# A change to a kernel

A Trainium2 kernel in raw Bass for eight cores. Each change is traced through the code before it is run; then its result is given, and at the end why.

## The inputs

From the reference program:

~~~python
kernel_name = 'mk_seq_postln_d1_jaxref_1024_752de4'
def setup_inputs(seed: int = 0):
    np.random.seed(seed)
    _w = jnp.asarray
    def _L0_attn_setup():
        import jax, jax.numpy as jnp
        import numpy as np
        D_MODEL = 1024
        B, S = (4, 4096)
        def _linear_scan(x_scan, a):
            def combine(l, r):
                al, xl = l
                ar, xr = r
                return (al * ar, ar * xl + xr)
            _, h = jax.lax.associative_scan(combine, (a, x_scan), axis=1)
            return h
        key = jax.random.key(seed)
        ks = jax.random.split(key, 4)
        scale = 1.0 / np.sqrt(D_MODEL)
        return {'x': jax.random.normal(ks[0], (B, S, D_MODEL), dtype=jnp.float32), 'Wg': jax.random.normal(ks[1], (D_MODEL, D_MODEL), dtype=jnp.float32) * scale, 'bg': jnp.zeros((D_MODEL,), dtype=jnp.float32), 'Wv': jax.random.normal(ks[2], (D_MODEL, D_MODEL), dtype=jnp.float32) * scale, 'bv': jnp.zeros((D_MODEL,), dtype=jnp.float32), 'Wd': jax.random.normal(ks[3], (D_MODEL, D_MODEL), dtype=jnp.float32) * scale, 'bd': jnp.ones((D_MODEL,), dtype=jnp.float32)}
    _L0_attn_in = _L0_attn_setup()
    def _L0_ffn_setup():
        import jax, jax.numpy as jnp
        import numpy as np
        DIM = 1024
        def _reference_tuple_inner(x, W_r, W_k, W_v, mu_r, mu_k):
            B, T, C = x.shape
            x_prev = jnp.concatenate([jnp.zeros((B, 1, C), x.dtype), x[:, :-1, :]], axis=1)
            xr = mu_r * x + (1.0 - mu_r) * x_prev
            xk = mu_k * x + (1.0 - mu_k) * x_prev
            r = jax.nn.sigmoid(jnp.einsum('btc,dc->btd', xr, W_r))
            k = jnp.einsum('btc,dc->btd', xk, W_k)
            k_act = jnp.square(jax.nn.relu(k))
            out = r * jnp.einsum('btc,dc->btd', k_act, W_v)
            new_state = x[:, -1, :]
            return (out, new_state)
        key = jax.random.key(seed)
        ks = jax.random.split(key, 6)
        B, T, C = (8, 2048, DIM)
        x = jax.random.normal(ks[0], (B, T, C), dtype=jnp.float32)
        s = 1.0 / np.sqrt(C)
        W_r = jax.random.uniform(ks[1], (C, C), jnp.float32, -s, s)
        W_k = jax.random.uniform(ks[2], (C, C), jnp.float32, -s, s)
        W_v = jax.random.uniform(ks[3], (C, C), jnp.float32, -s, s)
        mu_r = jax.random.uniform(ks[4], (C,), jnp.float32)
        mu_k = jax.random.uniform(ks[5], (C,), jnp.float32)
        return {'x': x, 'W_r': W_r, 'W_k': W_k, 'W_v': W_v, 'mu_r': mu_r, 'mu_k': mu_k}
    _L0_ffn_in = _L0_ffn_setup()
    _d = {
        "L0_attn_x": _L0_attn_in["x"],
        "L0_attn_Wg": _L0_attn_in["Wg"],
        "L0_attn_bg": _L0_attn_in["bg"],
        "L0_attn_Wv": _L0_attn_in["Wv"],
        "L0_attn_bv": _L0_attn_in["bv"],
        "L0_attn_Wd": _L0_attn_in["Wd"],
        "L0_attn_bd": _L0_attn_in["bd"],
        "L0_ffn_W_r": _L0_ffn_in["W_r"],
        "L0_ffn_W_k": _L0_ffn_in["W_k"],
        "L0_ffn_W_v": _L0_ffn_in["W_v"],
        "L0_ffn_mu_r": _L0_ffn_in["mu_r"],
        "L0_ffn_mu_k": _L0_ffn_in["mu_k"],
    }
    _x0 = _d["L0_attn_x"]
    _d["L0_attn_x"] = jax.random.normal(jax.random.fold_in(jax.random.key(seed), 1), (8, 4096, 1024), dtype=_x0.dtype)
    del _x0
    return _d
~~~

## The kernel

This version passes the check below. Parts that the changes do not touch are left out, as marked.

~~~python
import contextlib
import numpy as np
import concourse.bass as bass
import concourse.mybir as mybir
from concourse.bass_utils import run_bass_kernel_spmd
F32 = mybir.dt.float32
BF16 = mybir.dt.bfloat16
AF = mybir.ActivationFunctionType
ALU = mybir.AluOpType
D = 1024
NB = 8
T = 8
N = 512
SEQ = T * N
EPS = 1e-5
LAST = T - 1
H = N // 2
UNITS = [(t, k) for t in range(T) for k in range(NB)]
UIDX = {tk: u for u, tk in enumerate(UNITS)}
NU = len(UNITS)
NSLOT = NU + NB * T
END = NSLOT
STAT_AT = {t: 8 * t + 11 for t in range(T)}
STAT_AT.update({T + t: NU + 8 * t + (11 if t < T - 2 else 10) for t in range(T - 1)})
Q_STATS = {s: q for q, s in STAT_AT.items()}
Q_FIRST = {s + 1: q for q, s in STAT_AT.items()}
Q_SECOND = {s + 2: q for q, s in STAT_AT.items()}
Q_THIRD = {s + 3: q for q, s in STAT_AT.items()}
Q_FOURTH = {s + 4: q for q, s in STAT_AT.items()}
SUM_AT = {}
SQ_AT = {}
# ... lines 32 to 35 left out
    at = STAT_AT[t]
# ... lines 37 to 51 left out
MIX_AT = {}
for t in range(1, T):
    for k in range(NB):
        at = (2, 2, 3, 3, 4, 4, 5, 5) if t == 1 else (1, 2, 2, 3, 3, 4, 5, 5)
        MIX_AT.setdefault(NU + 8 * (t - 1) + at[k], []).append((t, k))
W_AT = {20 + 3 * i: (i // 4, i % 4) for i in range(12)}
ZUSE = {t: (t % 2, t // 2 + 1) for t in range(T)}
def build_nc():
    nc = bass.Bass("TRN2", target_bir_lowering=False)
    xt = nc.dram_tensor("xt", [T, 2, 128, 4 * N], F32, kind="ExternalInput").ap()
    wg_d = nc.dram_tensor("wg", [NB, 128, 1024], F32, kind="ExternalInput").ap()
    wv_d = nc.dram_tensor("wv", [NB, 128, 1024], F32, kind="ExternalInput").ap()
    wd_d = nc.dram_tensor("wd", [NB, 128, 1024], F32, kind="ExternalInput").ap()
    wr_d = nc.dram_tensor("wr", [NB, 128, 1024], F32, kind="ExternalInput").ap()
    wk_d = nc.dram_tensor("wk", [NB, 128, 1024], F32, kind="ExternalInput").ap()
    wo_d = nc.dram_tensor("wvf", [NB, 128, 1024], F32, kind="ExternalInput").ap()
    bpk_d = nc.dram_tensor("bpk", [128, 40], F32, kind="ExternalInput").ap()
    yt = nc.dram_tensor("yt", [T, 128, NB * N], F32, kind="ExternalOutput").ap()
    y1d = nc.dram_tensor("y1d", [128, NB * SEQ], F32, kind="Internal").ap()
    y1d3 = y1d.rearrange("p (k n) -> p k n", k=NB)
    es = contextlib.ExitStack()
    with es:
        def sb(name, shape, dt, stack=es):
            return stack.enter_context(nc.sbuf_tensor(name, shape, dt))
# ... lines 76 to 85 left out
        zs = sb("zs", [128, 4 * N], BF16)
        zq = sb("zq", [128, 4 * N], F32)
        acc = sb("acc", [128, 2 * N], F32)
        zqs = sb("zqs", [128, N], BF16)
        var = sb("var", [128, N], F32)
        bpk = sb("bpk_s", [128, 40], F32)
        ones = sb("ones", [128, 128], BF16)
        carry = sb("carry", [128, NB], F32)
        eps = sb("eps", [128, 1], F32)
        part_a = contextlib.ExitStack()
        wgb = sb("wgb", [128, 8192], BF16, part_a)
        wvb = sb("wvb", [128, 8192], BF16, part_a)
        wdb = sb("wdb", [128, 8192], BF16, part_a)
        xres = sb("xres", [128, 4 * N], F32, part_a)
        sg = sb("sg", [128, 2 * N], F32, part_a)
        aa = sb("aa", [128, 2 * N], F32, part_a)
        part_a.close()
        rb = [sb("r0", [128, NB * N], F32), sb("r1", [128, NB * N], F32)]
        kab = [sb("kab0", [128, NB * N], BF16), sb("kab1", [128, NB * N], BF16)]
# ... lines 105 to 107 left out
        bank = [es.enter_context(nc.psum_tensor(f"b{i}", [128, N], F32)) for i in range(6)]
        psm = es.enter_context(nc.psum_tensor("psm", [128, N], F32))
        psq = es.enter_context(nc.psum_tensor("psq", [128, N], F32))
        def sem(name):
            return es.enter_context(nc.semaphore(name))
# ... lines 113 to 121 left out
        s_yo = [[sem(f"y{i}_out{h}") for h in range(2)] for i in range(2)]
        s_trio, s_grp, s_stat = sem("trio"), sem("grp"), sem("stat")
        s_sg, s_tv, s_sd = sem("sg_done"), sem("tv_done"), sem("sd_done")
        s_msq, s_rs, s_zq = sem("msq"), sem("rs"), sem("zq_done")
        s_rl, s_kab, s_r = sem("rl_done"), sem("kab_done"), sem("r_done")
        s_xs, s_scan, s_var, s_sub, s_app = sem("xs"), sem("scan"), sem("var_done"), sem("sub"), sem("app")
        s_myk, s_myr, s_xk, s_xr, s_om = sem("muy_k"), sem("muy_r"), sem("xk_mix"), sem("xr_mix"), sem("om")
        s_aff, s_car, s_z, s_zs, s_res = sem("aff"), sem("car"), sem("z_add"), sem("zs_done"), sem("res_add")
        s_rend, s_zsv, s_end_st, s_end_sq = sem("res_end"), sem("zs_end"), sem("end_stat"), sem("end_msq")
        s_end_var, s_end_ln, s_end_rs = sem("end_var"), sem("end_ln"), sem("end_rs")
        s_end_sub, s_end_app, s_end_out = sem("end_sub"), sem("end_app"), sem("end_out")
        s_omu, s_zero = sem("omu"), sem("y1_zero")
        s_add1, s_add2, s_add3, s_zqs = sem("sq_add1"), sem("sq_add2"), sem("sq_add3"), sem("zqs_done")
        block = es.enter_context(nc.Block())
        zqb = zq[:, :].bitcast(BF16)
        xf = y1a[:, 0:NB * N]
        y1buf = [y1a, z0]
        xk = [xra, xbf[1]]
        xr = [xbf[0], xrb]
        xin = [xbf[0], xbf[1], xra]
        def blk(t, k):
            return t[:, k * N:(k + 1) * N]
        def ring(t, i, n):
            return t[:, (i % n) * N:(i % n + 1) * N]
        def zcols(q, lo, hi):
            if q >= T:
                return rb[(q - T) % 2][:, lo * N:hi * N]
            return (z0, z1)[ZUSE[q][0]][:, lo * N:hi * N]
        def z3(q, h):
            return zcols(q, 4 * h, 4 * h + 4).rearrange("p (k n) -> p k n", k=4)
        def y1now(t, k):
            return y1buf[t % 2][:, k * (N + 1) + 1:(k + 1) * (N + 1)]
        def half1(k, h):
            first = k * (N + 1) + 1 + h * H
            return y1buf[LAST % 2][:, first:first + H]
        def y1prev(t, k):
            return y1buf[t % 2][:, k * (N + 1):k * (N + 1) + N]
        rend = rb[LAST % 2]
        endv = var
        pm = (psm, bank[(24 * LAST + 32) % 6])
        pq = (psq, bank[(24 * LAST + 33) % 6])
        def cols(h):
            return slice(h * H, (h + 1) * H)
        def half(t, k, h):
            return t[:, k * N + h * H:k * N + (h + 1) * H]
        def halves(t, k, n, h):
            return t[:, k * N:(k + n) * N].rearrange("p (k n) -> p k n", k=n)[:, :, h * H:(h + 1) * H]
        def over4(t):
            return bass.AP(t, 0, [[N, 128], [0, 4], [1, H]])
        mean4 = bass.AP(psm, 0, [[N, 128], [0, 4], [1, N]])
        rstd4 = bass.AP(psq, 0, [[N, 128], [0, 4], [1, N]])
        def wt(w, k, kc):
            return w[:, (k * 8 + kc) * 128:(k * 8 + kc + 1) * 128]
        @block.sync
        def _(sp):
            for k in range(NB):
                sp.dma_start(out=blk(xf, k), in_=xt[0, k // 4][:, (k % 4) * N:(k % 4 + 1) * N]).then_inc(s_xf[k], 16)
            sp.dma_start(out=bpk[:, :], in_=bpk_d).then_inc(s_bpk, 16)
            def load_res(u):
                t, k = UNITS[u]
                sp.wait_ge(s_z, u - 3 if u >= 12 else u - 7)
                sp.dma_start(out=ring(xres, u, 4), in_=xt[t, k // 4][:, (k % 4) * N:(k % 4 + 1) * N]).then_inc(s_xres[u % 4], 16)
            def load_y1(t, k):
                b, n = ZUSE[t]
                sp.wait_ge(s_st[b][k // 4], 16 * n)
                if t == 0:
                    sp.wait_ge(s_zero, 1)
                    sp.dma_start(out=y1now(0, k), in_=y1d3[:, k, 0:N]).then_inc(s_y1[k], 16)
                    return
                b, n = ZUSE[t - 1]
                sp.wait_ge(s_st[b][k // 4], 16 * n)
                if t == 1:
                    sp.wait_ge(s_st[0][0], 16 * ZUSE[6][1])
                    sp.wait_ge(s_st[0][1], 16 * ZUSE[6][1])
                else:
                    sp.wait_ge(s_res, 8 * (t - 2) + k + 1)
                sp.dma_start(out=y1buf[t % 2][:, k * (N + 1):(k + 1) * (N + 1)],
                             in_=y1d3[:, k, t * N - 1:(t + 1) * N]).then_inc(s_y1[k], 16)
            def store(q, h):
                sp.wait_ge(s_app, 2 * q + h + 1)
                if q < T:
                    sp.dma_start(out=y1d3[:, 4 * h:4 * h + 4, q * N:(q + 1) * N],
                                 in_=z3(q, h)).then_inc(s_st[ZUSE[q][0]][h], 16)
                else:
                    sp.dma_start(out=yt[q - T][:, 4 * h * N:(4 * h + 4) * N],
                                 in_=zcols(q, 4 * h, 4 * h + 4)).then_inc(s_yo[(q - T) % 2][h], 16)
            for s in range(END):
                if 8 <= s + 3 < NU:
                    load_res(s + 3)
                if s in Q_THIRD:
                    store(Q_THIRD[s], 0)
                if s in Q_FOURTH:
                    store(Q_FOURTH[s], 1)
                if s == 44:
                    for k in range(NB):
                        load_y1(0, k)
                if s == NU - 1:
                    for k in range(NB):
                        load_y1(1, k)
                if s >= NU + 7:
                    t, j = (s - NU - 7) // 8 + 2, (s - NU - 7) % 8
                    if t < T and j < 3:
                        for k in ((0, 1), (2, 3, 4), (5, 6, 7))[j]:
                            load_y1(t, k)
            yl = yt[LAST].rearrange("p (k n) -> p k n", k=NB)
            for h in range(2):
                for j in range(2):
                    sp.wait_ge(s_end_app, 2 * h + j + 1)
                    sp.dma_start(out=yl[:, 4 * j:4 * j + 4, cols(h)],
                                 in_=halves(rend, 4 * j, 4, h)).then_inc(s_end_out, 16)
            for i in range(2):
                for h in range(2):
                    sp.wait_ge(s_yo[i][h], 16 * (T // 2 - i))
            sp.wait_ge(s_end_out, 64)
        @block.gpsimd
        def _(g):
            def load_x(t, h):
                if t >= 3:
                    last = UIDX[(t - 3, NB - 1)]
                    g.wait_ge(s_trio, 3 * last + 3)
                g.dma_start(out=xin[t % 3][:, 4 * h * N:(4 * h + 4) * N], in_=xt[t, h]).then_inc(s_xbf[t % 3], 16)
            def load_wa(k):
                cols = slice(k * 1024, (k + 1) * 1024)
                g.dma_start(out=wgb[:, cols], in_=wg_d[k]).then_inc(s_wa[k][0], 16)
                g.dma_start(out=wvb[:, cols], in_=wv_d[k]).then_inc(s_wa[k][1], 16)
                g.dma_start(out=wdb[:, cols], in_=wd_d[k]).then_inc(s_wa[k][2], 16)
            load_wa(0)
            g.wait_ge(s_xf[4], 16)
            for k in range(1, 4):
                load_wa(k)
            def affine(u):
                g.wait_ge(s_sd, u + 1)
                g.tensor_scalar(out=ring(aa, u, 2), in0=ring(aa, u, 2), scalar1=0.998, scalar2=0.001,
                                op0=ALU.mult, op1=ALU.add).then_inc(s_aff, 1)
            def z_add(u):
                t, k = UNITS[u]
                g.wait_ge(s_scan, u + 1)
                zb = zcols(t, k, k + 1)
                g.tensor_copy(out=carry[:, k:k + 1], in_=zb[:, N - 1:N]).then_inc(s_car, 1)
                g.wait_ge(s_car, u + 1)
                if t == 0:
                    residual = blk(xf, k)
                else:
                    g.wait_ge(s_xres[u % 4], 16 * (u // 4 - 1))
                    residual = ring(xres, u, 4)
                g.tensor_tensor(out=zb, in0=zb, in1=residual, op=ALU.add).then_inc(s_z, 1)
            def pair_sum(q, k):
                if q < T:
                    g.wait_ge(s_z, UIDX[(q, 4 + k)] + 1)
                else:
                    g.wait_ge(s_res, 8 * (q - T) + 4 + k + 1)
                if q >= 1:
                    g.wait_ge(s_stat, q)
                g.tensor_tensor(out=blk(zs, k), in0=zcols(q, k, k + 1), in1=zcols(q, 4 + k, 5 + k),
                                op=ALU.add).then_inc(s_zs, 1)
            def res_add(t, k):
                g.wait_ge(s_om, 8 * t + k + 1)
                zb = blk(rb[t % 2], k)
                g.tensor_tensor(out=zb, in0=zb, in1=y1now(t, k), op=ALU.add).then_inc(s_res, 1)
            for s in range(END):
                if s < NU:
# ... lines 283 to 298 left out
                if s == 12:
                    g.wait_ge(s_z, 8)
                    g.memset(bass.AP(y1a, 0, [[NB * (N + 1), 128], [N + 1, NB]]), 0.0).then_inc(s_zero, 1)
                if s in W_AT:
                    of, c = W_AT[s]
                    cols_c = slice(c * 2048, (c + 1) * 2048)
                    if of == 0:
                        g.dma_start(out=wrb[:, cols_c].rearrange("p (k n) -> p k n", k=2), in_=wr_d[2 * c:2 * c + 2].rearrange("k p n -> p k n")).then_inc(s_wr, 16)
                    elif of == 1:
                        g.dma_start(out=wob[:, cols_c].rearrange("p (k n) -> p k n", k=2), in_=wo_d[2 * c:2 * c + 2].rearrange("k p n -> p k n")).then_inc(s_wo, 16)
                    else:
                        g.dma_start(out=wkb[:, cols_c].rearrange("p (k n) -> p k n", k=2), in_=wk_d[2 * c:2 * c + 2].rearrange("k p n -> p k n")).then_inc(s_wk, 16)
            def res_half(j):
                h, k = j // 8, j % 8
                g.wait_ge(s_om, 8 * LAST + j + 1)
                zb = half(rend, k, h)
                g.tensor_tensor(out=zb, in0=zb, in1=half1(k, h), op=ALU.add).then_inc(s_res, 1)
            def pair_half(h, k):
                g.wait_ge(s_res, 8 * LAST + 8 * h + 4 + k + 1)
                g.tensor_tensor(out=half(zs, k, h), in0=half(rend, k, h), in1=half(rend, 4 + k, h),
                                op=ALU.add).then_inc(s_zs, 1)
            for h in range(2):
                for k in range(NB - h):
                    res_half(8 * h + k)
                    if h == 1 and 4 <= k < 6:
                        pair_half(h, k - 4)
        @block.scalar
        def _(a):
            a.wait_ge(s_bpk, 16)
            a.wait_ge(s_const, 4)
            def evac(u):
                t, k = UNITS[u]
                b = 3 * (u % 2)
                if u >= 2:
                    a.wait_ge(s_scan, u - 1)
                a.wait_ge(s_trio, 3 * u + 1)
# ... lines 335 to 342 left out
            def square(q, p):
                if q < T:
                    a.wait_ge(s_z, UIDX[(q, 2 * p + 1)] + 1)
                else:
                    a.wait_ge(s_res, 8 * (q - T) + 2 * p + 2)
                if p >= 2:
                    a.wait_ge(s_add1, q + 1)
                elif q >= 1:
                    a.wait_ge(s_zqs, q)
                a.activation(out=zq[:, (p % 2) * 2 * N:(p % 2 + 1) * 2 * N], in_=zcols(q, 2 * p, 2 * p + 2),
                             func=AF.Square).then_inc(s_zq, 1)
            def square_mean(q):
                a.wait_ge(s_stat, q + 1)
                a.activation(out=var[:, :], in_=psm[:, :], func=AF.Square).then_inc(s_msq, 1)
            def rstd(q):
                a.wait_ge(s_var, q + 1)
                a.activation(out=var[:, :], in_=var[:, :], func=AF.Ln, bias=eps[:, 0:1]).then_inc(s_msq, 1)
                a.wait_ge(s_msq, 2 * q + 2)
                a.activation(out=psq[:, :], in_=var[:, :], func=AF.Exp, scale=-0.5).then_inc(s_rs, 1)
            def relu(n):
                t, k = n // 8, n % 8
                gidx = 24 * t + k
                a.wait_ge(s_grp, gidx + 1)
                if n >= 2:
                    a.wait_ge(s_kab, n - 1)
                else:
                    a.wait_ge(s_scan, NU)
                a.activation(out=ring(rl, n, 2), in_=bank[gidx % 6][:, :], func=AF.Relu).then_inc(s_rl, 1)
            def relu_square(n):
                t, k = n // 8, n % 8
                a.wait_ge(s_rl, n + 1)
                if t >= 2:
                    a.wait_ge(s_grp, 24 * (t - 2) + 24)
                a.activation(out=blk(kab[t % 2], k), in_=ring(rl, n, 2), func=AF.Square).then_inc(s_kab, 1)
            def gate(n):
                t, k = n // 8, n % 8
                gidx = 24 * t + 8 + k
                a.wait_ge(s_grp, gidx + 1)
                if t >= 2:
                    a.wait_ge(s_yo[t % 2][k // 4], 16 * (t // 2))
                a.activation(out=blk(rb[t % 2], k), in_=bank[gidx % 6][:, :], func=AF.Sigmoid).then_inc(s_r, 1)
            def muy_k(t, k):
                a.wait_ge(s_y1[k], 16 * (t + 1))
                if t == 1 and k < 2:
                    a.wait_ge(s_xr, 8)
                elif 8 * t + k >= 2:
                    a.wait_ge(s_xk, 8 * t + k - 1)
                a.activation(out=ring(muy, k, 2), in_=y1now(t, k), func=AF.Copy,
                             scale=bpk[:, 32 + k:33 + k]).then_inc(s_myk, 1)
            def muy_r(t, k):
                a.wait_ge(s_y1[k], 16 * (t + 1))
                if t == 0 and k < 2:
                    a.wait_ge(s_xk, 8)
                elif t == 1 and k < 2:
                    a.wait_ge(s_scan, NU)
                else:
                    a.wait_ge(s_xr, 8 * t + k - 1)
                a.activation(out=ring(muy2 if t else muy, k, 2), in_=y1now(t, k), func=AF.Copy,
                             scale=bpk[:, 24 + k:25 + k]).then_inc(s_myr, 1)
            for s in range(END):
                if s in Q_FIRST:
# ... lines 404 to 419 left out
                if NU - 15 <= s < NU - 7:
                    muy_k(0, s - NU + 15)
                if NU - 7 <= s < NU + 1:
                    muy_r(0, s - NU + 7)
                for t, k in MIX_AT.get(s, ()):
                    muy_k(t, k)
                    muy_r(t, k)
                if s in Q_FIRST:
                    rstd(Q_FIRST[s])
            def square_half(h, k, n, added, count):
                a.wait_ge(added, count)
                if h == 0 and k == 0:
                    a.wait_ge(s_stat, 2 * T - 1)
                a.activation(out=halves(zqb, k, n, h), in_=halves(rend, k, n, h), func=AF.Square).then_inc(s_zq, 1)
            def statistics(h):
                a.wait_ge(s_end_st, h + 1)
                a.activation(out=endv[:, cols(h)], in_=pm[h][:, 0:H], func=AF.Square).then_inc(s_end_sq, 1)
                a.wait_ge(s_end_var, h + 1)
                a.activation(out=endv[:, cols(h)], in_=endv[:, cols(h)], func=AF.Ln,
                             bias=eps[:, 0:1]).then_inc(s_end_ln, 1)
                a.wait_ge(s_end_ln, h + 1)
                a.activation(out=pq[h][:, 0:H], in_=endv[:, cols(h)], func=AF.Exp,
                             scale=-0.5).then_inc(s_end_rs, 1)
            for k in range(0, NB, 2):
                square_half(0, k, 2, s_res, 8 * LAST + k + 2)
            statistics(0)
            for k in range(0, 6, 2):
                square_half(1, k, 2, s_res, 8 * LAST + 8 + k + 2)
            square_half(1, 6, 1, s_res, 8 * LAST + 8 + 7)
            square_half(1, 7, 1, s_rend, 1)
            statistics(1)
        @block.vector
        def _(v):
            v.memset(ones[:, :], 1.0 / D).then_inc(s_const, 1)
            v.memset(zs[:, 0:N], 0.0).then_inc(s_const, 1)
            v.memset(carry[:, :], 0.0).then_inc(s_const, 1)
            v.memset(eps[:, :], EPS).then_inc(s_const, 1)
            for k in range(NB):
                v.wait_ge(s_xf[k], 16)
                v.tensor_copy(out=blk(xbf[0], k), in_=blk(xf, k)).then_inc(s_xc, 1)
            v.wait_ge(s_bpk, 16)
            v.wait_ge(s_const, 4)
            v.tensor_scalar(out=omu[:, :], in0=bpk[:, 24:40], scalar1=-1.0, scalar2=1.0,
                            op0=ALU.mult, op1=ALU.add).then_inc(s_omu, 1)
            v.wait_ge(s_omu, 1)
            def product(u):
                b = 3 * (u % 2)
                v.wait_ge(s_sg, u + 1)
                v.wait_ge(s_tv, u + 1)
                v.tensor_tensor(out=ring(sg, u, 2), in0=ring(sg, u, 2), in1=bank[b + 1][:, :],
                                op=ALU.mult).then_inc(s_xs, 1)
            def scan(u):
                t, k = UNITS[u]
                v.wait_ge(s_aff, u + 1)
                v.wait_ge(s_xs, u + 1)
                if t >= 1:
                    v.wait_ge(s_car, UIDX[(t - 1, k)] + 1)
                b, n = ZUSE[t]
                if n >= 2:
                    v.wait_ge(s_st[b][k // 4], 16 * (n - 1))
                v.tensor_tensor_scan(out=zcols(t, k, k + 1), data0=ring(aa, u, 2), data1=ring(sg, u, 2),
                                     initial=carry[:, k:k + 1], op0=ALU.mult, op1=ALU.add).then_inc(s_scan, 1)
            def variance(q):
                v.wait_ge(s_msq, 2 * q + 1)
                v.tensor_tensor(out=var[:, :], in0=psq[:, :], in1=var[:, :],
                                op=ALU.subtract).then_inc(s_var, 1)
            def centre(q, h):
                v.wait_ge(s_zs, 4 * q + 4)
                v.wait_ge(s_zq, 4 * q + 4)
                v.tensor_tensor(out=z3(q, h), in0=z3(q, h), in1=mean4, op=ALU.subtract).then_inc(s_sub, 1)
            def scale(q, h):
                v.wait_ge(s_rs, q + 1)
                v.wait_ge(s_sub, 2 * q + h + 1)
                v.tensor_tensor(out=z3(q, h), in0=z3(q, h), in1=rstd4, op=ALU.mult).then_inc(s_app, 1)
            def add_first(q):
                v.wait_ge(s_zq, 4 * q + 2)
                v.tensor_tensor(out=acc[:, :], in0=zq[:, 0:2 * N], in1=zq[:, 2 * N:4 * N],
                                op=ALU.add).then_inc(s_add1, 1)
            def add_second(q):
                v.wait_ge(s_zq, 4 * q + 4)
                v.tensor_tensor(out=zq[:, 0:2 * N], in0=zq[:, 0:2 * N], in1=zq[:, 2 * N:4 * N],
                                op=ALU.add).then_inc(s_add2, 1)
            def add_third(q):
                v.wait_ge(s_add2, q + 1)
                v.tensor_tensor(out=acc[:, :], in0=acc[:, :], in1=zq[:, 0:2 * N], op=ALU.add).then_inc(s_add3, 1)
                v.wait_ge(s_add3, q + 1)
                if q >= 1:
                    v.wait_ge(s_stat, q)
                v.tensor_tensor(out=zqs[:, :], in0=acc[:, 0:N], in1=acc[:, N:2 * N],
                                op=ALU.add).then_inc(s_zqs, 1)
            def mix_k(t, k):
                v.wait_ge(s_myk, 8 * t + k + 1)
                if t == 0:
                    v.wait_ge(s_zero, 1)
                if t < 2:
                    v.wait_ge(s_trio, 3 * UIDX[((5, 7)[t], NB - 1)] + 3)
                else:
                    v.wait_ge(s_grp, 24 * (t - 2) + 8)
                v.scalar_tensor_tensor(out=blk(xk[t % 2], k), in0=y1prev(t, k), scalar=omu[:, 8 + k:9 + k],
                                       in1=ring(muy, k, 2), op0=ALU.mult, op1=ALU.add).then_inc(s_xk, 1)
            def mix_r(t, k):
                v.wait_ge(s_myr, 8 * t + k + 1)
                if t == 0:
                    v.wait_ge(s_trio, 3 * UIDX[(6, NB - 1)] + 3)
                elif t == 1:
                    v.wait_ge(s_z, NU)
                else:
                    v.wait_ge(s_grp, 24 * (t - 2) + 16)
                v.scalar_tensor_tensor(out=blk(xr[t % 2], k), in0=y1prev(t, k), scalar=omu[:, k:k + 1],
                                       in1=ring(muy2 if t else muy, k, 2), op0=ALU.mult,
                                       op1=ALU.add).then_inc(s_xr, 1)
            def gated(t, k):
                gidx = 24 * t + 16 + k
                v.wait_ge(s_r, 8 * t + k + 1)
                v.wait_ge(s_grp, gidx + 1)
                zb = blk(rb[t % 2], k)
                v.tensor_tensor(out=zb, in0=zb, in1=bank[gidx % 6][:, :], op=ALU.mult).then_inc(s_om, 1)
            for s in range(END):
                if s in ADD1_AT and s < NU + 8:
# ... lines 539 to 569 left out
                if NU - 7 <= s < NU + 1:
                    mix_r(0, s - NU + 7)
                for t, k in MIX_AT.get(s, ()):
                    mix_k(t, k)
                    mix_r(t, k)
            def gated_half(j):
                h, k = j // 8, j % 8
                v.wait_ge(s_r, 8 * LAST + k + 1)
                v.wait_ge(s_grp, 24 * LAST + 16 + j + 1)
                zb = half(rend, k, h)
                v.tensor_tensor(out=zb, in0=zb, in1=bank[(24 * LAST + 16 + j) % 6][:, 0:H],
                                op=ALU.mult).then_inc(s_om, 1)
            def variance_half(h):
                v.wait_ge(s_end_sq, h + 1)
                v.tensor_tensor(out=endv[:, cols(h)], in0=pq[h][:, 0:H], in1=endv[:, cols(h)],
                                op=ALU.subtract).then_inc(s_end_var, 1)
            def centre_half(h, j):
                zb = halves(rend, 4 * j, 4, h)
                v.tensor_tensor(out=zb, in0=zb, in1=over4(pm[h]), op=ALU.subtract).then_inc(s_end_sub, 1)
            def scale_half(h, j):
                v.wait_ge(s_end_rs, h + 1)
                v.wait_ge(s_end_sub, 2 * h + j + 1)
                zb = halves(rend, 4 * j, 4, h)
                v.tensor_tensor(out=zb, in0=zb, in1=over4(pq[h]), op=ALU.mult).then_inc(s_end_app, 1)
            def pair_first(k):
                v.wait_ge(s_res, 8 * LAST + 4 + k + 1)
                if k == 0:
                    v.wait_ge(s_stat, 2 * T - 1)
                v.tensor_tensor(out=half(zs, k, 0), in0=half(rend, k, 0), in1=half(rend, 4 + k, 0),
                                op=ALU.add).then_inc(s_zsv, 1)
            for j in range(6):
                gated_half(j)
            for j in range(6, 10):
                gated_half(j)
                pair_first(j - 6)
            gated_half(10)
            variance_half(0)
            gated_half(11)
            centre_half(0, 0)
            gated_half(12)
            centre_half(0, 1)
            gated_half(13)
            scale_half(0, 0)
            gated_half(14)
            gated_half(15)
            v.wait_ge(s_om, 8 * LAST + 16)
            v.tensor_tensor(out=half(rend, 7, 1), in0=half(rend, 7, 1), in1=half1(7, 1),
                            op=ALU.add).then_inc(s_rend, 1)
            v.wait_ge(s_res, 8 * LAST + 15)
            v.tensor_tensor(out=half(zs, 2, 1), in0=half(rend, 2, 1), in1=half(rend, 6, 1),
                            op=ALU.add).then_inc(s_zsv, 1)
            v.wait_ge(s_rend, 1)
            v.tensor_tensor(out=half(zs, 3, 1), in0=half(rend, 3, 1), in1=half(rend, 7, 1),
                            op=ALU.add).then_inc(s_zsv, 1)
            scale_half(0, 1)
            variance_half(1)
            centre_half(1, 0)
            centre_half(1, 1)
            scale_half(1, 0)
            scale_half(1, 1)
        @block.tensor
        def _(p):
            p.wait_ge(s_const, 4)
            for _ in range(36):
                p.matmul(out=psm[:, :], lhsT=ones[:, :], rhs=zs[:, 0:N], start=True, stop=True)
            def trio(u):
                t, k = UNITS[u]
                b = 3 * (u % 2)
                if u == 0:
# ... lines 639 to 659 left out
            def group(t, i):
# ... lines 661 to 663 left out
                if old < 0:
                    u = NU - 2 + gidx // 3
                    p.wait_ge((s_sg, s_xs, s_sd)[gidx % 3], u + 1)
                else:
                    p.wait_ge((s_rl, s_r, s_om)[old % 24 // 8], 8 * (old // 24) + old % 8 + 1)
                w = (wkb, wrb, wob)[kind]
                rhs = (xk[t % 2], xr[t % 2], kab[t % 2])[kind]
# ... lines 671 to 682 left out
            def stats(q):
                if q >= 1:
                    p.wait_ge(s_app, 2 * q)
                for k in range(4):
                    p.wait_ge(s_zs, 4 * q + k + 1)
                    p.matmul(out=psm[:, :], lhsT=ones[:, :], rhs=blk(zs, k), start=(k == 0), stop=(k == 3))
                p.wait_ge(s_zqs, q + 1)
                p.matmul(out=psq[:, :], lhsT=ones[:, :], rhs=zqs[:, :], start=True, stop=True).then_inc(s_stat, 1)
            for s in range(END):
# ... lines 692 to 700 left out
            def out_half(j):
                h, k = j // 8, j % 8
                gidx = 24 * LAST + 16 + j
                if j < 6:
                    p.wait_ge(s_r, 8 * LAST + j + 3)
                else:
                    p.wait_ge(s_om, 8 * LAST + j - 5)
                for kc in range(NB):
                    if j == 0:
                        p.wait_ge(s_kab, 8 * LAST + kc + 1)
                    mm = p.matmul(out=bank[gidx % 6][:, 0:H], lhsT=wt(wob, k, kc), rhs=half(kab[LAST % 2], kc, h),
                                  start=(kc == 0), stop=(kc == NB - 1))
                mm.then_inc(s_grp, 1)
            def stat_half(h):
                if h == 0:
                    p.wait_ge(s_app, 2 * (2 * T - 1))
                else:
                    p.wait_ge(s_om, 8 * LAST + 12)
                sums = 4 * (2 * T - 1)
                for k in range(NB - 2 * h):
                    p.wait_ge(s_zq, sums + 4 * h + k // 2 + 1)
                    p.matmul(out=pq[h][:, 0:H], lhsT=ones[:, :], rhs=half(zqb, k, h), start=(k == 0),
                             stop=(k == NB - 1))
                for k in range(4):
                    if h == 0:
                        p.wait_ge(s_zsv, k + 1)
                    elif k < 2:
                        p.wait_ge(s_zs, sums + k + 1)
                    else:
                        p.wait_ge(s_zsv, 4 + k - 1)
                    mm = p.matmul(out=pm[h][:, 0:H], lhsT=ones[:, :], rhs=half(zs, k, h), start=(k == 0),
                                  stop=(k == 3))
                for k in range(NB - 2 * h, NB):
                    p.wait_ge(s_zq, sums + 4 + k - 2)
                    mm = p.matmul(out=pq[h][:, 0:H], lhsT=ones[:, :], rhs=half(zqb, k, h), start=False,
                                  stop=(k == NB - 1))
                mm.then_inc(s_end_st, 1)
            for j in range(11):
                out_half(j)
# ... lines 740 to 744 left out
def slab_lin(w):
    return np.ascontiguousarray(
        np.asarray(w, np.float32).reshape(8, 128, 8, 128)
        .transpose(2, 1, 0, 3).reshape(NB, 128, 1024))
def kernel(L0_attn_x, L0_attn_Wg, L0_attn_bg, L0_attn_Wv, L0_attn_bv, L0_attn_Wd,
           L0_attn_bd, L0_ffn_W_r, L0_ffn_W_k, L0_ffn_W_v, L0_ffn_mu_r, L0_ffn_mu_k):
    x = np.asarray(L0_attn_x, dtype=np.float32)
    B = x.shape[0]
# ... lines 753 to 765 left out
    in_maps = []
    for b in range(B):
        m = dict(shared)
        m["xt"] = np.ascontiguousarray(
            x[b].reshape(T, N, 2, 4, 128).transpose(0, 2, 4, 3, 1)).reshape(T, 2, 128, 4 * N)
        in_maps.append(m)
    res = run_bass_kernel_spmd(nc, in_maps, core_ids=list(range(B)))
    out = np.empty((B, SEQ, D), dtype=np.float32)
    for b in range(B):
        out[b] = np.asarray(res.results[b]["yt"]).reshape(T, 128, NB, N).transpose(0, 3, 2, 1).reshape(SEQ, D)
    return out
~~~

## The check

Each version is built for the chip and then run in the instruction-level simulator with its race detector on. The run must end, and the outputs must be finite and agree with the reference within bounds. A version can fail by a data race, a semaphore race, a deadlock, NaN or inf, wrong values, a read of memory that it has not written, or a refusal by the build. The simulator fills memory that was never written with NaN and refuses most reads of bytes that still belong to an earlier tile. The race detector takes semaphore waits and drains, with what follows from them, as order. Queue order serves between TensorE's matmuls and transposes, except in the row-tile case below; on another engine it does not order a compute instruction's write after an earlier compute instruction's read, whatever the distance. It also counts as data races, when nothing orders them, two engines on one PSUM bank and 32-partition quadrant, reads included; two matmuls from different row tiles of one tiling mode into one bank and quadrant; and two Pool instructions in which different Q7 cores both read or both write the same 16 partitions, the cores being counted from each operand's start partition. A wait on an engine's compute instruction covers its earlier compute instructions. Most reads of SBUF or PSUM bytes last written under another tensor's name are refused, padding included.

## Change 1, to the kernel above

~~~diff
--- before.py
+++ after.py
@@ -92,6 +92,7 @@
         ones = sb("ones", [128, 128], BF16)
         carry = sb("carry", [128, NB], F32)
         eps = sb("eps", [128, 1], F32)
+        warm = sb("warm", [128, 1], F32)
         part_a = contextlib.ExitStack()
         wgb = sb("wgb", [128, 8192], BF16, part_a)
         wvb = sb("wvb", [128, 8192], BF16, part_a)
@@ -130,6 +131,8 @@
         s_rend, s_zsv, s_end_st, s_end_sq = sem("res_end"), sem("zs_end"), sem("end_stat"), sem("end_msq")
         s_end_var, s_end_ln, s_end_rs = sem("end_var"), sem("end_ln"), sem("end_rs")
         s_end_sub, s_end_app, s_end_out = sem("end_sub"), sem("end_app"), sem("end_out")
+        s_end_mc, s_end_rc = sem("end_mean_copy"), sem("end_rs_copy")
+        s_end_subg, s_end_appg, s_end_outg = sem("end_sub_g"), sem("end_app_g"), sem("end_out_g")
         s_omu, s_zero = sem("omu"), sem("y1_zero")
         s_add1, s_add2, s_add3, s_zqs = sem("sq_add1"), sem("sq_add2"), sem("sq_add3"), sem("zqs_done")
         block = es.enter_context(nc.Block())
@@ -166,8 +169,14 @@
             return t[:, k * N + h * H:k * N + (h + 1) * H]
         def halves(t, k, n, h):
             return t[:, k * N:(k + n) * N].rearrange("p (k n) -> p k n", k=n)[:, :, h * H:(h + 1) * H]
-        def over4(t):
-            return bass.AP(t, 0, [[N, 128], [0, 4], [1, H]])
+        def rhalf(k, n, h):
+            return rend[:, h * 4 * N + k * H:h * 4 * N + (k + n) * H]
+        def rblocks(k, n, h):
+            return rhalf(k, n, h).rearrange("p (k n) -> p k n", k=n)
+        def over(t, n):
+            return bass.AP(t, 0, [[N, 128], [0, n], [1, H]])
+        def over_acc(first, n):
+            return bass.AP(acc, first, [[2 * N, 128], [0, n], [1, H]])
         mean4 = bass.AP(psm, 0, [[N, 128], [0, 4], [1, N]])
         rstd4 = bass.AP(psq, 0, [[N, 128], [0, 4], [1, N]])
         def wt(w, k, kc):
@@ -223,16 +232,21 @@
                     if t < T and j < 3:
                         for k in ((0, 1), (2, 3, 4), (5, 6, 7))[j]:
                             load_y1(t, k)
-            yl = yt[LAST].rearrange("p (k n) -> p k n", k=NB)
-            for h in range(2):
-                for j in range(2):
-                    sp.wait_ge(s_end_app, 2 * h + j + 1)
-                    sp.dma_start(out=yl[:, 4 * j:4 * j + 4, cols(h)],
-                                 in_=halves(rend, 4 * j, 4, h)).then_inc(s_end_out, 16)
+            def store_end(h, lo, hi, count):
+                first = h * 4 * N + lo * H
+                sp.wait_ge(s_end_app, count)
+                sp.dma_start(out=yt[LAST][:, first:first + (hi - lo) * H],
+                             in_=rhalf(lo, hi - lo, h)).then_inc(s_end_out, 16)
+            store_end(0, 0, 2, 1)
+            store_end(0, 2, 4, 2)
+            store_end(0, 4, 6, 3)
+            store_end(1, 0, 2, 4)
+            store_end(1, 2, 5, 5)
             for i in range(2):
                 for h in range(2):
                     sp.wait_ge(s_yo[i][h], 16 * (T // 2 - i))
-            sp.wait_ge(s_end_out, 64)
+            sp.wait_ge(s_end_out, 5 * 16)
+            sp.wait_ge(s_end_outg, 2 * 16)
         @block.gpsimd
         def _(g):
             def load_x(t, h):
@@ -311,17 +325,28 @@
             def res_half(j):
                 h, k = j // 8, j % 8
                 g.wait_ge(s_om, 8 * LAST + j + 1)
-                zb = half(rend, k, h)
-                g.tensor_tensor(out=zb, in0=zb, in1=half1(k, h), op=ALU.add).then_inc(s_res, 1)
+                g.tensor_tensor(out=rhalf(k, 1, h), in0=rhalf(k, 1, h), in1=half1(k, h),
+                                op=ALU.add).then_inc(s_res, 1)
             def pair_half(h, k):
                 g.wait_ge(s_res, 8 * LAST + 8 * h + 4 + k + 1)
-                g.tensor_tensor(out=half(zs, k, h), in0=half(rend, k, h), in1=half(rend, 4 + k, h),
+                g.tensor_tensor(out=half(zs, k, h), in0=rhalf(k, 1, h), in1=rhalf(4 + k, 1, h),
                                 op=ALU.add).then_inc(s_zs, 1)
+            def apply_pool(h, lo, n):
+                g.wait_ge(s_end_st, h + 1)
+                g.wait_ge(s_end_mc, h + 1)
+                g.tensor_tensor(out=rblocks(lo, n, h), in0=rblocks(lo, n, h), in1=over_acc(h * H, n),
+                                op=ALU.subtract).then_inc(s_end_subg, 1)
+                g.wait_ge(s_end_rc, h + 1)
+                g.wait_ge(s_end_subg, h + 1)
+                g.tensor_tensor(out=rblocks(lo, n, h), in0=rblocks(lo, n, h), in1=over_acc(N + h * H, n),
+                                op=ALU.mult).then_inc(s_end_appg, 1)
             for h in range(2):
                 for k in range(NB - h):
                     res_half(8 * h + k)
-                    if h == 1 and 4 <= k < 6:
+                    if h == 1 and 4 <= k:
                         pair_half(h, k - 4)
+            apply_pool(0, 6, 2)
+            apply_pool(1, 5, 3)
         @block.scalar
         def _(a):
             a.wait_ge(s_bpk, 16)
@@ -378,6 +403,13 @@
                 t, k = n // 8, n % 8
                 gidx = 24 * t + 8 + k
                 a.wait_ge(s_grp, gidx + 1)
+                if t == LAST:
+                    a.wait_ge(s_yo[t % 2][0], 16 * (t // 2))
+                    a.wait_ge(s_yo[t % 2][1], 16 * (t // 2))
+                    a.activation(out=rend[:, :].rearrange("p (h k n) -> p h k n", h=2, k=NB)[:, :, k, :],
+                                 in_=bank[gidx % 6][:, :].rearrange("p (h n) -> p h n", h=2),
+                                 func=AF.Sigmoid).then_inc(s_r, 1)
+                    return
                 if t >= 2:
                     a.wait_ge(s_yo[t % 2][k // 4], 16 * (t // 2))
                 a.activation(out=blk(rb[t % 2], k), in_=bank[gidx % 6][:, :], func=AF.Sigmoid).then_inc(s_r, 1)
@@ -426,20 +458,22 @@
                     muy_r(t, k)
                 if s in Q_FIRST:
                     rstd(Q_FIRST[s])
+            a.activation(out=warm[:, :], in_=eps[:, :], func=AF.Ln)
             def square_half(h, k, n, added, count):
                 a.wait_ge(added, count)
                 if h == 0 and k == 0:
                     a.wait_ge(s_stat, 2 * T - 1)
-                a.activation(out=halves(zqb, k, n, h), in_=halves(rend, k, n, h), func=AF.Square).then_inc(s_zq, 1)
+                a.activation(out=halves(zqb, k, n, h), in_=rblocks(k, n, h), func=AF.Square).then_inc(s_zq, 1)
             def statistics(h):
                 a.wait_ge(s_end_st, h + 1)
-                a.activation(out=endv[:, cols(h)], in_=pm[h][:, 0:H], func=AF.Square).then_inc(s_end_sq, 1)
                 a.wait_ge(s_end_var, h + 1)
                 a.activation(out=endv[:, cols(h)], in_=endv[:, cols(h)], func=AF.Ln,
                              bias=eps[:, 0:1]).then_inc(s_end_ln, 1)
                 a.wait_ge(s_end_ln, h + 1)
                 a.activation(out=pq[h][:, 0:H], in_=endv[:, cols(h)], func=AF.Exp,
                              scale=-0.5).then_inc(s_end_rs, 1)
+                a.activation(out=acc[:, N + h * H:N + (h + 1) * H], in_=endv[:, cols(h)], func=AF.Exp,
+                             scale=-0.5).then_inc(s_end_rc, 1)
             for k in range(0, NB, 2):
                 square_half(0, k, 2, s_res, 8 * LAST + k + 2)
             statistics(0)
@@ -448,6 +482,10 @@
             square_half(1, 6, 1, s_res, 8 * LAST + 8 + 7)
             square_half(1, 7, 1, s_rend, 1)
             statistics(1)
+            for h, lo in ((0, 6), (1, 5)):
+                a.wait_ge(s_end_appg, h + 1)
+                a.dma_start(out=yt[LAST][:, h * 4 * N + lo * H:(h + 1) * 4 * N],
+                            in_=rhalf(lo, NB - lo, h)).then_inc(s_end_outg, 16)
         @block.vector
         def _(v):
             v.memset(ones[:, :], 1.0 / D).then_inc(s_const, 1)
@@ -576,26 +614,32 @@
                 h, k = j // 8, j % 8
                 v.wait_ge(s_r, 8 * LAST + k + 1)
                 v.wait_ge(s_grp, 24 * LAST + 16 + j + 1)
-                zb = half(rend, k, h)
-                v.tensor_tensor(out=zb, in0=zb, in1=bank[(24 * LAST + 16 + j) % 6][:, 0:H],
+                v.tensor_tensor(out=rhalf(k, 1, h), in0=rhalf(k, 1, h), in1=bank[(24 * LAST + 16 + j) % 6][:, 0:H],
                                 op=ALU.mult).then_inc(s_om, 1)
             def variance_half(h):
+                v.wait_ge(s_end_st, h + 1)
+                if h == 0:
+                    v.wait_ge(s_rs, 2 * T - 1)
+                v.tensor_tensor(out=endv[:, cols(h)], in0=pm[h][:, 0:H], in1=pm[h][:, 0:H],
+                                op=ALU.mult).then_inc(s_end_sq, 1)
                 v.wait_ge(s_end_sq, h + 1)
                 v.tensor_tensor(out=endv[:, cols(h)], in0=pq[h][:, 0:H], in1=endv[:, cols(h)],
                                 op=ALU.subtract).then_inc(s_end_var, 1)
-            def centre_half(h, j):
-                zb = halves(rend, 4 * j, 4, h)
-                v.tensor_tensor(out=zb, in0=zb, in1=over4(pm[h]), op=ALU.subtract).then_inc(s_end_sub, 1)
-            def scale_half(h, j):
+                v.tensor_copy(out=acc[:, h * H:(h + 1) * H], in_=pm[h][:, 0:H]).then_inc(s_end_mc, 1)
+            def centre_half(h, lo, n):
+                v.wait_ge(s_end_st, h + 1)
+                v.tensor_tensor(out=rblocks(lo, n, h), in0=rblocks(lo, n, h), in1=over(pm[h], n),
+                                op=ALU.subtract).then_inc(s_end_sub, 1)
+            def scale_half(h, lo, n, count):
                 v.wait_ge(s_end_rs, h + 1)
-                v.wait_ge(s_end_sub, 2 * h + j + 1)
-                zb = halves(rend, 4 * j, 4, h)
-                v.tensor_tensor(out=zb, in0=zb, in1=over4(pq[h]), op=ALU.mult).then_inc(s_end_app, 1)
+                v.wait_ge(s_end_sub, count)
+                v.tensor_tensor(out=rblocks(lo, n, h), in0=rblocks(lo, n, h), in1=over(pq[h], n),
+                                op=ALU.mult).then_inc(s_end_app, 1)
             def pair_first(k):
                 v.wait_ge(s_res, 8 * LAST + 4 + k + 1)
                 if k == 0:
                     v.wait_ge(s_stat, 2 * T - 1)
-                v.tensor_tensor(out=half(zs, k, 0), in0=half(rend, k, 0), in1=half(rend, 4 + k, 0),
+                v.tensor_tensor(out=half(zs, k, 0), in0=rhalf(k, 1, 0), in1=rhalf(4 + k, 1, 0),
                                 op=ALU.add).then_inc(s_zsv, 1)
             for j in range(6):
                 gated_half(j)
@@ -605,28 +649,27 @@
             gated_half(10)
             variance_half(0)
             gated_half(11)
-            centre_half(0, 0)
+            centre_half(0, 0, 2)
             gated_half(12)
-            centre_half(0, 1)
+            centre_half(0, 2, 2)
             gated_half(13)
-            scale_half(0, 0)
+            scale_half(0, 0, 2, 1)
             gated_half(14)
             gated_half(15)
             v.wait_ge(s_om, 8 * LAST + 16)
-            v.tensor_tensor(out=half(rend, 7, 1), in0=half(rend, 7, 1), in1=half1(7, 1),
+            v.tensor_tensor(out=rhalf(7, 1, 1), in0=rhalf(7, 1, 1), in1=half1(7, 1),
                             op=ALU.add).then_inc(s_rend, 1)
-            v.wait_ge(s_res, 8 * LAST + 15)
-            v.tensor_tensor(out=half(zs, 2, 1), in0=half(rend, 2, 1), in1=half(rend, 6, 1),
+            v.wait_ge(s_rend, 1)
+            v.tensor_tensor(out=half(zs, 3, 1), in0=rhalf(3, 1, 1), in1=rhalf(7, 1, 1),
                             op=ALU.add).then_inc(s_zsv, 1)
-            v.wait_ge(s_rend, 1)
-            v.tensor_tensor(out=half(zs, 3, 1), in0=half(rend, 3, 1), in1=half(rend, 7, 1),
-                            op=ALU.add).then_inc(s_zsv, 1)
-            scale_half(0, 1)
+            scale_half(0, 2, 2, 2)
             variance_half(1)
-            centre_half(1, 0)
-            centre_half(1, 1)
-            scale_half(1, 0)
-            scale_half(1, 1)
+            centre_half(1, 0, 2)
+            centre_half(0, 4, 2)
+            centre_half(1, 2, 3)
+            scale_half(0, 4, 2, 4)
+            scale_half(1, 0, 2, 3)
+            scale_half(1, 2, 3, 5)
         @block.tensor
         def _(p):
             p.wait_ge(s_const, 4)
@@ -724,10 +767,10 @@
                 for k in range(4):
                     if h == 0:
                         p.wait_ge(s_zsv, k + 1)
-                    elif k < 2:
+                    elif k < 3:
                         p.wait_ge(s_zs, sums + k + 1)
                     else:
-                        p.wait_ge(s_zsv, 4 + k - 1)
+                        p.wait_ge(s_zsv, 5)
                     mm = p.matmul(out=pm[h][:, 0:H], lhsT=ones[:, :], rhs=half(zs, k, h), start=(k == 0),
                                   stop=(k == 3))
                 for k in range(NB - 2 * h, NB):
@@ -772,5 +815,7 @@
     res = run_bass_kernel_spmd(nc, in_maps, core_ids=list(range(B)))
     out = np.empty((B, SEQ, D), dtype=np.float32)
     for b in range(B):
-        out[b] = np.asarray(res.results[b]["yt"]).reshape(T, 128, NB, N).transpose(0, 3, 2, 1).reshape(SEQ, D)
+        y = np.asarray(res.results[b]["yt"])
+        out[b, :LAST * N] = y[:LAST].reshape(LAST, 128, NB, N).transpose(0, 3, 2, 1).reshape(LAST * N, D)
+        out[b, LAST * N:] = y[LAST].reshape(128, 2, NB, H).transpose(1, 3, 2, 0).reshape(N, D)
     return out
~~~

### Trace

1. The hunks in order.
 - `warm` [128,1] fp32 is added, then five semaphores: `s_end_mc`, `s_end_rc`, `s_end_subg`, `s_end_appg`, `s_end_outg`.
 - `rhalf`/`rblocks`/`over`/`over_acc` replace `over4`; `rend` becomes half-major.
 - Sync: five `store_end` calls, with final waits of 80 and 32.
 - Pool: `res_half`/`pair_half` use the new layout, pair 2 of half 1 is added, and `apply_pool` is new.
 - Scalar: `gate` gets a LAST form; `warm` Ln; `statistics` loses its Square and gains a second Exp into `acc`; two DMAs are added.
 - Vector: `variance_half` squares the mean and copies it to `acc`; `centre_half`/`scale_half` are resized; pair 2 of half 1 and its `s_res` wait are removed.
 - Tensor: `stat_half` waits are renumbered. Host: the last tile is decoded separately.

2. Layout. `rhalf(k, n, h)` starts at h*2048 + k*256. The gate view `"p (h k n)"` with h=2, k=8 puts block k, half h at the same column: k=0 at 0 and 2048, k=3 at 768 and 2816, k=7 at 1792 and 3840. The host reshape `(128, 2, NB, H)` and transpose (1,3,2,0) give token h*256+n and channel k*128+p. They agree.

3. Could gate(7, 0) overwrite tile 5 still being stored from `rb[1]`? It waits both `s_yo[1][0]` and `s_yo[1][1]` at 16*3 = 48, and t = 1, 3, 5 give exactly 48 each. The q=13 stores are issued at slots NU+54 and NU+55, before tile 7's groups can be due from NU+56. The slots of `gate` are in left-out lines, but the store needs nothing from tile 7's groups or gates. No cycle appears.

4. `warm`: Ln reads `eps`, written by the fourth memset, and scalar waits `s_const` 4 at the start. ln(1e-5) is finite and nothing reads `warm`.

5. `acc` reuse. Its last old reader is the final add of `add_third(14)`, which increments `s_zqs` to 15. `stats(14)` waits for 15, and `s_end_st` 1 comes from a later TensorE matmul. Vector's `tensor_copy` into `acc[:, 0:256]` follows `v.wait_ge(s_end_st, 1)`, so it is ordered. Scalar's Exp into `acc[:, 512:768]` waits `s_end_var` 1, a later vector instruction. Pool's reads wait `s_end_mc` and `s_end_rc`. All closed.

6. `variance_half`. `endv` is `var`; its last scalar reader is `rstd(14)`, and `v.wait_ge(s_rs, 15)` covers it. The new square has `in0=pm[h][:, 0:H], in1=pm[h][:, 0:H]`, two PSUM tensor inputs of one Vector instruction. The Trainium skill's PSUM page allows at most one; the second is read as zeros with no error reported. The mean square would then be dropped: the variance becomes E[y²]. The channel mean of a normalised tile plus a product with symmetric `W_v` is small against a variance near or above 1, so the numeric effect may stay inside the bounds. Whether the builder refuses the form is not shown. This is a real fault, but its report is uncertain.

7. Banks. pm[1] = bank[200 % 6] = 2 and pq[1] = bank[201 % 6] = 3. Their earlier users are out halves 10 (194 % 6 = 2) and 11 (3). `stat_half(1)` waits `s_om` 8*LAST+12 = 68, which is after both gated reads. Scalar's write of pq[h] waits `s_end_var`, after vector's read of it. The second Exp reads SBUF `endv`. No new bank pair meets.

8. Pool counts. In half 1, `res_half` runs for k = 0..6, so `s_res` ends at 56+15 = 71. `pair_half(1, 2)` waits 56+8+4+2+1 = 71, which is met. `s_zs` gains 3, and `stat_half(1)` waits sums+1, +2, +3 for k<3. `s_zsv` gets 4 from `pair_first` and one more, giving 5, which k=3 waits. The counts fit. The write to zs (2, half 1) follows pool's `s_om` 69 wait, and vector's `pair_first(0)` wait on `s_stat` 15 precedes that increment, so `stats(14)` has read `zs`.

9. `apply_pool(0, 6, 2)` waits `s_end_st` 1. Behind it lie `s_zq` sums+4 (squares) and `s_zsv` 4 (pair reads). `apply_pool(1, 5, 3)` waits `s_end_st` 2, behind which lie `s_zs` sums+3, `s_zsv` 5 and `s_zq` sums+9. Vector covers k 0..5 of half 0 and 0..4 of half 1, so the regions are disjoint.

10. End counts on vector. `centre_half` order: (0,0),(0,2),(1,0),(0,4),(1,2), so `s_end_sub` is 1,2,3,4,5. The scale waits are 1,2,4,3,5, matching. `s_end_app` order is (0,0),(0,2),(0,4),(1,0),(1,2), the order of `store_end` 1..5. Scalar's DMAs wait `s_end_appg` 1 and 2 and give 32 on `s_end_outg`.

11. The removed wait. The old text had `v.wait_ge(s_res, 8 * LAST + 15)` before vector's pair 2 and pair 3. The new text is `v.wait_ge(s_rend, 1)` and then `v.tensor_tensor(out=half(zs, 3, 1), in0=rhalf(3, 1, 1), in1=rhalf(7, 1, 1), ...)`. `rhalf(7,1,1)` is vector's own write, counted by `s_rend`. Who wrote `rhalf(3,1,1)`, columns 2816..3071? `gated_half(11)` on vector, then pool's `res_half(11)`, in place, incrementing `s_res` to 56+12 = 68. Does vector know of 68 by any route?

12. Candidate routes.
 - Vector's direct `s_res` waits end at `pair_first(3)`: 56+8 = 64.
 - `s_om` 72 and `s_rend` are vector's own. Pool waits for vector there, not the reverse.
 - `s_end_st` 1: `stat_half(0)` needs `s_zq` sums+4, from half-0 squares that wait `s_res` up to 64.
 - `s_end_rs` 1, in `scale_half(0, 0, 2, 1)`: scalar's `statistics(0)` precedes every half-1 square in scalar's program.
 - `s_grp` up to out half 15: `out_half(j)` waits `s_om` 8*LAST+j-5 from j = 6 on, `s_r` before that, and has no `s_res` wait.
 - `stat_half(1)` needs `s_zsv` 5, the very increment of this instruction, so it cannot stand before it.

 The calls in lines 740 to 744 are left out, but the printed bodies of `out_half` and `stat_half(0)` carry no half-1 residual knowledge.

13. So pool's write of `rhalf(3,1,1)` and vector's read are unordered. In time pool probably finishes `res_half(11)` before `gated_half(15)` ends, so values could come out right, but a detector that takes only waits and drains, with what follows from them, as order sees the pair on every schedule.

14. Weighing. The missing edge from `s_res` 68 to vector's half-1 pair 3 is certain from the printed lines. The two-PSUM-input square is a second fault: it could be refused at build, which would come first, yet the skill describes it as silent and its value effect is slight. The forecast is a data race on `rend` between pool and vector, with a build refusal as the main alternative.

Verdict before the run: it fails with a data race (chance of passing: 4 in 100).

### Result

The version was refused by the build.

~~~text
AssertionError: tensor_tensor: in0 and in1 cannot both be in PSUM; an instruction reads at most one non-scalar input from PSUM (copy one to SBUF first)
  line 808, in kernel: nc = build_nc()
  line 489, in build_nc: @block.vector
  line 650, in _: variance_half(0)
  line 623, in variance_half: v.tensor_tensor(out=endv[:, cols(h)], in0=pm[h][:, 0:H], in1=pm[h][:, 0:H],
~~~

## Trying a fix

Step 6 found the refused form: in `variance_half(0)`, `tensor_tensor` takes `pm[h][:, 0:H]` as both in0 and in1, two PSUM inputs. The copy into `acc` is therefore moved before the square, which can then read `acc`. Step 11's missing order to `s_res` 68 is mended too.

~~~diff
--- before.py
+++ after.py
@@ -621,10 +621,11 @@
                 if h == 0:
                     v.wait_ge(s_rs, 2 * T - 1)
-                v.tensor_tensor(out=endv[:, cols(h)], in0=pm[h][:, 0:H], in1=pm[h][:, 0:H],
+                v.tensor_copy(out=acc[:, h * H:(h + 1) * H], in_=pm[h][:, 0:H]).then_inc(s_end_mc, 1)
+                v.wait_ge(s_end_mc, h + 1)
+                v.tensor_tensor(out=endv[:, cols(h)], in0=acc[:, h * H:(h + 1) * H], in1=acc[:, h * H:(h + 1) * H],
                                 op=ALU.mult).then_inc(s_end_sq, 1)
                 v.wait_ge(s_end_sq, h + 1)
                 v.tensor_tensor(out=endv[:, cols(h)], in0=pq[h][:, 0:H], in1=endv[:, cols(h)],
                                 op=ALU.subtract).then_inc(s_end_var, 1)
-                v.tensor_copy(out=acc[:, h * H:(h + 1) * H], in_=pm[h][:, 0:H]).then_inc(s_end_mc, 1)
             def centre_half(h, lo, n):
                 v.wait_ge(s_end_st, h + 1)
@@ -661,4 +662,5 @@
                             op=ALU.add).then_inc(s_rend, 1)
             v.wait_ge(s_rend, 1)
+            v.wait_ge(s_res, 8 * LAST + 12)
             v.tensor_tensor(out=half(zs, 3, 1), in0=rhalf(3, 1, 1), in1=rhalf(7, 1, 1),
                             op=ALU.add).then_inc(s_zsv, 1)
~~~

The square now reads only `acc` in SBUF, after a wait on the copy, and the variance subtraction keeps one PSUM input. `s_end_mc` still gains one per half. The wait for `s_res` 68 orders `res_half(11)` before Vector's pair 3; Pool reaches 68 on `s_om` counts issued earlier, so no cycle arises. The refusal stopped the build inside Vector's block, so the remaining Vector and TensorE lines have not been tested; a further fault there is the main risk. Chance of passing: 88 in 100.

The patched version passed the check.

The run confirms that with the mean copied to `acc` first, the square is accepted by the build, and that the rest of the Vector and TensorE lines pass; the patched version was not run on a chip. The patch cures the fault, but the copy now stands before the square, with a wait between. `in1` could have stayed `pm[h][:, 0:H]`. The wait for `s_res` 68 was not tested alone.

## Why change 1 failed

The builder's assertion decides the case, and the Trainium skill's PSUM page gives the same limit for VectorE. The rule counts operands, not distinct tensors, so one tensor named twice still breaks it. Before the change scalar squared the mean with `AF.Square`, which has one tensor input.

The second fault did not show in a run, since the build stopped first. Its rule is that a read of what another engine wrote needs a wait with that write behind it. The old `v.wait_ge(s_res, 8 * LAST + 15)` gave Vector's pair 3 that order.

On a chip. The build refuses this version, so no program exists and nothing reaches a chip.

The trace in hindsight. Step 14 went wrong, not the finding. Step 6 quoted the operand pair and the limit of one PSUM tensor input, then left it as "Whether the builder refuses the form is not shown". Step 14 read the skill's remark that the chip reports no error as if it described the builder too, and ranked a race first. The check lists "a refusal by the build" among the failures, and since each version is built before it is run, a refusal comes before any simulated race.

Steps 11 to 13 name a second fault, the missing order between `res_half(11)` and Vector's pair 3. The patched version adds that order together with the cure of the refusal. The race itself was never seen in a run; "on every schedule" is the trace's inference. That no other route gives Vector the count 68 is read from the printed lines alone, since the TensorE calls in lines 740 to 744 are left out.

To carry over. When a change moves a square from a one-input activation to a Vector `tensor_tensor`, count its non-scalar PSUM inputs, the same tensor named twice counting as two. Where an operand fault can be seen from the instruction's own operands, weigh a build refusal ahead of a race, since the build comes first; not every hardware rule is checked by a build.
